# A change to a kernel

A Trainium2 kernel in raw Bass. Each change is traced through the code before it is run; then its result is given, and at the end why.

## The inputs

From the reference program:

~~~python
kernel_name = 'mk_metaformer_d2_conv_nhwc768_r4_fcccb0'
~~~

The reference program's inputs, by name, type and shape:

~~~text
x: float32 [8, 16, 16, 192]
L0_conv_qkv_w: float32 [576, 192]
L0_conv_qkv_b: float32 [576]
L0_conv_proj_w: float32 [192, 192]
L0_conv_proj_b: float32 [192]
L0_conv_rel_pos_h: float32 [27, 16]
L0_conv_rel_pos_w: float32 [27, 16]
L0_ffn_Wg: float32 [192, 8]
L0_ffn_bg: float32 [8]
L0_ffn_W1: float32 [8, 192, 768]
L0_ffn_b1: float32 [8, 768]
L0_ffn_W2: float32 [8, 768, 192]
L0_ffn_b2: float32 [8, 192]
L1_conv_qkv_w: float32 [144, 48]
L1_conv_proj_w: float32 [192, 192]
L1_conv_proj_b: float32 [192]
L1_ffn_gate_w: float32 [8, 192]
L1_ffn_w1: float32 [8, 192, 768]
L1_ffn_b1: float32 [8, 768]
L1_ffn_w2: float32 [8, 768, 192]
L1_ffn_b2: float32 [8, 192]
~~~

## The kernel

This version passes the check below. Parts that the changes do not touch are left out, as marked.

~~~python
from contextlib import ExitStack
import concourse.bass as bass
from concourse import mybir
F32 = mybir.dt.float32
F32R = mybir.dt.float32r
BF16 = mybir.dt.bfloat16
F16 = mybir.dt.float16
I32 = mybir.dt.int32
ALU = mybir.AluOpType
ACT = mybir.ActivationFunctionType
AX = mybir.AxisListType
P = 128
IMGS, SIDE, C = 8, 16, 192
PIX = SIDE * SIDE
T = IMGS * PIX
TILES = T // P
KC = 96
BLKS = 4
BT = T // BLKS
TPB = BT // P
NEG = -float(2 ** 30)
WS, NH, HD = 14, 12, 16
WA = WS * WS
WAH = WA // 2
# ... lines 25 to 27 left out
NB = 2 * NB1
PADS = 240
HG = 6
# ... lines 31 to 42 left out
DIL = (1, 2, 3)
GRP, GCH = 4, C // 4
SPU = 8
E, F, FT = 8, 768, 768 // P
SLOTS = 42
MT = (2 * T - E) // P + E
KA, KB = P, C - P
W1C, W2C = 2 * F, FT * C
LN_EPS = (1e-6, 1e-5, 1e-6, 1e-5)
def build(nc, a, out):
    ctx = ExitStack()
    with ctx:
        def sb(name, shape, dt=F32):
            return ctx.enter_context(nc.sbuf_tensor(name, shape, dt))
        def sem(name):
            return ctx.enter_context(nc.semaphore(name))
        def dram(name, shape):
            return nc.dram_tensor(name, shape, F32, kind="Internal").ap()
        qd = dram("qd", [BLKS, QDROWS, NH, BT])
# ... lines 62 to 68 stand in the diff
        xnT_v = xnT[0:KC, :].rearrange("p (k t) -> p k t", k=2)
        xn = sb("xn", [P, 2, TPB, C])
# ... lines 71 to 77 stand in the diff
        bg = [sb(f"bg{l}", [P, E]) for l in range(2)]
        b1s = [sb(f"b1s{l}", [P, E * FT]) for l in range(2)]
        bqk0 = sb("bqk0", [P, 3])
        stats = sb("stats", [P, BLKS, TPB, 6])
# ... lines 82 to 87 left out
        qq = sb("qq", [P, 6144], F32R)
        kk = sb("kk", [P, 6144], F32R)
        pk = sb("pk", [P, NH, PADS], F32R)
# ... lines 91 to 97 left out
        rt = sb("rt", [P, 2816])
# ... lines 99 to 101 left out
        ROUTE_STEPS = [0]
        ps = ctx.enter_context(nc.psum_tensor("ps", [P, 8, 512], F32))
        at = 0
        CST, CST_AT = {}, {}
# ... lines 106 to 109 left out
        ident = CST["ident"]
        trib, iotb, onesb, iotsb = (CST[n].bitcast(BF16) for n in ("tri", "iot", "ones", "slots"))
        maskb = CST["mask"].bitcast(BF16).rearrange("p (h n) -> p h n", h=2)
        def ar(word, shape, parts=P):
            n = 1
            for s in shape:
                n *= s
            v = arena[0:parts, word:word + n]
            names = "abcd"[:len(shape)]
            if len(shape) > 1:
                v = v.rearrange(f"p ({' '.join(names)}) -> p {' '.join(names)}",
                                **{k: s for k, s in zip(names, shape)})
            return v
        def xt_(word, shape, parts=P):
            n = 1
            for s in shape:
                n *= s
            v = xnT[0:parts, word:word + n]
            names = "abcd"[:len(shape)]
            if len(shape) > 1:
                v = v.rearrange(f"p ({' '.join(names)}) -> p {' '.join(names)}",
                                **{k: s for k, s in zip(names, shape)})
            return v
# ... lines 133 to 170 left out
        def s_(name):
            if name not in S:
                S[name] = sem(name)
            return S[name]
# ... lines 175 to 179 left out
        first, rest = range(1), range(1, BLKS)
# ... lines 181 to 269 left out
        def nx_copy(act, l, b):
# ... lines 271 to 276 left out
            for half in range(2):
                cols = slice(half * BT // 2, (half + 1) * BT // 2)
                nc.scalar.activation(xnTb[b % 2][:, :, cols], ps[0:KC, u:u + 2, cols], ACT.Copy)\
                    .then_inc(s_("nx_copied"), 1)
        def router_logits(pe, l, b, lo=0, hi=TPB):
# ... lines 282 to 290 left out
        def window_pieces(s):
            rest = s[:, 2 * WA:BT].rearrange("p (i n) -> p i n", i=2)
            return (s[:, 0:2 * WA].rearrange("p (i y x) -> p i y x", i=2, x=WS),
                    rest[:, :, 0:NBD].rearrange("p i (y x) -> p i y x", x=SIDE - WS),
                    rest[:, :, NBD:NB1].rearrange("p i (y x) -> p i y x", x=WS))
        def natural_pieces(s):
            v = s.rearrange("p (i y x) -> p i y x", i=2, y=SIDE)
            return v[:, :, 0:WS, 0:WS], v[:, :, :, WS:SIDE], v[:, :, WS:SIDE, 0:WS]
        ST, SM, PV, MISC = 0, 2, 5, 6
# ... lines 300 to 307 left out
        def misc_uses():
# ... lines 309 to 313 left out
            for b in range(BLKS):
                def at(s, slot):
# ... lines 316 to 338 left out
        FULL, EMPTIED, BEFORE, BANK = {}, {}, {}, {}
# ... lines 340 to 345 left out
        for kind, b, start, end in sorted(misc_uses(), key=lambda use: use[2]):
            if start < len(FRONT):
                bank = start % 8
            else:
                bank = min((MISC, MISC + 1), key=lambda k: busy[k][0])
# ... lines 351 to 359 left out
        def stores(kind):
            lo, hi = slice(0, H0), slice(H0, NH)
# ... lines 362 to 382 left out
        def attn0_sync(sp):
            def load(b, cc):
                G = b * CPB + cc
                if b:
                    sp.wait_ge(s_("st_done"), (G - CPB + 1) * HC * UNITS)
                else:
                    sp.wait_ge(s_("k_rows"), cc + 1)
                sp.wait_ge(s_(f"kept_a{b}"), 8 * 16)
                if cc >= 2:
                    sp.wait_ge(s_(f"kept_b{b}"), 8 * 16)
                hs = slice(cc * HC, (cc + 1) * HC)
                for r, lo, hi in ((0, 0, 32), (R_DUP, 0, HD), (R_REL2, 32, QLO), (R_LO, QLO, QDROWS)):
                    sp.dma_start(q0[r:r + hi - lo, cc].bitcast(F32), qd[b, lo:hi, hs]).then_inc(s_(f"chunk_in{cc}"), 16)
                for r, lo in ((R_HI, 0), (R_DUP, HD), (R_LO, 0)):
                    sp.dma_start(k0[r:r + HD, cc].bitcast(F32), kd[b, lo:lo + HD, hs]).then_inc(s_(f"chunk_in{cc}"), 16)
# ... lines 398 to 420 left out
        def attn0_pool(pool):
# ... lines 422 to 425 left out
            def heads_split(kind, b):
                m = int(kind[1])
                pool.wait_ge(s_(EMPTIED[kind, b][0]), EMPTIED[kind, b][1])
                if m < 2:
                    rows = P if m == 0 else P // 2
# ... lines 431 to 471 left out
        def attn0_vector(v):
# ... lines 473 to 486 left out
            def values(b, g):
                v.wait_ge(s_("misc_full"), FULL[f"v{g}", b])
                bank, hs = BANK[f"v{g}", b], slice(g * HG, (g + 1) * HG)
                bias = bv0[:].rearrange("p (h c) -> p h c", c=HD)[:, hs]
                nc.vector.tensor_tensor(v0[b % 2][0:WAH, 0:4, hs, 0:HD],
                                        ps[0:WAH, bank, 0:4 * KC].rearrange("p (k h c) -> p k h c", k=4, c=HD),
                                        bias[0:WAH].unsqueeze(1).broadcast_to([WAH, 4, HG, HD]), ALU.add)
                nc.vector.tensor_tensor(v0[b % 2][0:NB, 4, hs, 0:HD],
                                        ps[0:NB, bank, 4 * KC:5 * KC].rearrange("p (h c) -> p h c", c=HD),
                                        bias[0:NB], ALU.add).then_inc(s_("dve_emptied"), 1)
# ... lines 497 to 546 left out
            for b in range(BLKS):
                for s in range(STEPS):
                    H = b * NH + s
# ... lines 550 to 562 left out
        def attn0_tensor(pe):
# ... lines 564 to 599 left out
            def values(b, g):
                bank_free(pe, f"v{g}", b)
                for k in range(5):
                    rows = NB if k == 4 else WAH
                    for kc in range(2):
                        last = mm(ps[0:rows, BANK[f"v{g}", b], k * KC:(k + 1) * KC],
                                  xnTb[b % 2][:, kc, k * WAH:k * WAH + rows],
                                  wv0[:, kc, g * KC:(g + 1) * KC], start=kc == 0, stop=kc == 1)
                last.then_inc(s_("misc_full"), 1)
# ... lines 609 to 625 left out
            def scores(H, u):
                b, cc, j = H // NH, H // HC % CPB, H % HC
                if j == 0 and u == 0:
                    pe.wait_ge(s_(f"nm_in{cc}"), (b + 1) * 16)
                n = H * UNITS + u
                bank = ST + n % 2
                if n >= 2:
                    pe.wait_ge(s_("exp_done"), n - 1)
                q, k, p_ = q0[0:R_MAX + 1, cc, j], k0[0:R_MAX + 1, cc, j], pk[0:R_MAX + 1, cc * HC + j]
                if u < 2:
                    for c in range(2):
                        at = u * WA + c * WAH
                        last = mm(ps[0:WAH, bank, c * WA:(c + 1) * WA], k[:, at:at + WAH], q[:, u * WA:(u + 1) * WA],
                                  start=True, stop=True)
                else:
                    rhs = q[:, 2 * WA:BT]
                    mm(ps[0:NB, bank, 0:NB], k[:, 2 * WA:BT], rhs, start=True, stop=True)
                    for c in range(2):
                        last = mm(ps[0:NB, bank, (c + 1) * NB:(c + 2) * NB], p_[:, c * NB:(c + 1) * NB], rhs,
                                  start=True, stop=True)
                last.then_inc(s_("st_done"), 1)
# ... lines 647 to 795 left out
            for b in range(BLKS):
                for s in range(STEPS):
                    H = b * NH + s
# ... lines 799 to 817 left out
        def attn0_scalar(act):
            def exponentials(H, u):
                n = H * UNITS + u
                act.wait_ge(s_("st_done"), n + 1)
                if H >= EXPS and u == 0:
                    act.wait_ge(s_("pv_done"), (H - EXPS) // HP + 1)
                if u < 2:
                    e = nc.scalar.activation(pa[H % EXPS][0:WAH, u], ps[0:WAH, ST + n % 2, 0:2 * WA], ACT.Exp)
                else:
                    e = nc.scalar.activation(pb[H % EXPS][0:NB],
                                             ps[0:NB, ST + n % 2, 0:3 * NB].rearrange("p (c n) -> p c n", c=3), ACT.Exp)
                e.then_inc(s_("exp_done"), 1)
# ... lines 830 to 833 left out
            def round_heads(b, m):
# ... lines 835 to 837 left out
                bank = BANK[f"t{m}", b]
# ... lines 839 to 841 left out
            def copy_relative(b, m):
                rows = H0 * WS if m < 2 else P - HD // 2
# ... lines 844 to 910 left out
            for b in range(BLKS):
                for s in range(STEPS):
                    H = b * NH + s
# ... lines 914 to 926 left out
        RANKS, TOTALS, TABLES, PIECE = 5, 6, 7, 8
        DOWN, XT = 6, 7
        TRIPS = MT // 3
        COLS = 2 * TILES
# ... lines 931 to 962 left out
        def moe_vector(v, l):
            vec = nc.vector
            at = [0]
# ... lines 966 to 976 left out
            logits, masked, shifted, place, ex = (tmp(TILES, E) for _ in range(5))
# ... lines 978 to 982 left out
            pos, row, tile_, place_, slab = (tmp(COLS) for _ in range(5))
# ... lines 984 to 986 left out
            count = [l * ROUTE_STEPS[0]]
# ... lines 988 to 1001 left out
            for k, (src, value) in enumerate(((logits, top), (masked, second))):
# ... lines 1003 to 1007 left out
                if k == 0:
                    vec.tensor_tensor(shifted, logits, per_token(top), ALU.subtract).then_inc(s_("shifted"), 1)
# ... lines 1010 to 1012 left out
            vec.tensor_copy(totb[:], ps[:, TOTALS, 0:2].unsqueeze(2).broadcast_to([P, 2, P])).then_inc(s_("totals_out"), 1)
# ... lines 1014 to 1017 left out
            step(vec.tensor_tensor(below, CST["lt"].rearrange("p (a b) -> p a b", a=E),
                                   tiles.unsqueeze(1).broadcast_to([P, E, E]), ALU.mult))
# ... lines 1020 to 1031 left out
            def rows_hot(i):
                cs = slice(i * PIECE, (i + 1) * PIECE)
                return vec.tensor_tensor(rowhot[:, cs], iotb.unsqueeze(1).broadcast_to([P, PIECE, P]),
                                         place_[:, cs].unsqueeze(2).broadcast_to([P, PIECE, P]), ALU.is_equal)
            vec.tensor_tensor(ids, iotsb.unsqueeze(1).broadcast_to([P, COLS, SLOTS]),
                              slab.unsqueeze(2).broadcast_to([P, COLS, SLOTS]), ALU.is_equal).then_inc(s_("tilehot"), 1)
# ... lines 1038 to 1049 left out
            vec.tensor_scalar(gidx[:], table, -1.0, 0.0, ALU.add, ALU.max).then_inc(s_("routed"), 1)
# ... lines 1051 to 1068 left out
            n0 = l * MT
# ... lines 1070 to 1073 left out
            def result(n, trip, r):
                e = v.value_load(te[0:1, bass.ds(n - n0, 1)], min_val=0, max_val=E - 1)
                v.wait_ge(s_("down_done"), n + 1 + 2)
                v.wait_ge(s_(f"scattered{r}"), (trip + l * TRIPS) * 16)
                vec.tensor_tensor(ys[r], ps[:, DOWN, 0:C], b2s[:, e, :], ALU.add).then_inc(s_("y_ready"), 1)
# ... lines 1079 to 1093 left out
            v.wait_ge(s_("te_ready"), l + 1)
            for r in range(2):
                expert_weights(n0 + r, 0, r, False)
# ... lines 1097 to 1102 stand in the diff
                    if k:
                        v.wait_ge(s_("first_added"), l * BLKS + b + 1)
                    for t in range(b * TPB, (b + 1) * TPB):
                        last = vec.scalar_tensor_tensor(x_sb[:, t], yt[:, t, k], gw[:, k, t:t + 1], x_sb[:, t],
                                                        ALU.mult, ALU.add)
                    last.then_inc(s_("combined" if k else "first_added"), 1)
                if l == 0 and b % 2:
                    v.wait_ge(s_("combined"), b + 1)
                    ln_attn1(v, b // 2)
        def moe_tensor(pe, l):
            n0 = l * MT
            mm = nc.tensor.matmul
# ... lines 1115 to 1130 left out
            for h in range(2):
                last = mm(ps[:, RANKS, 0:COLS * E + E], totb[:, h], maskb[:, h], start=False, stop=h == 1,
                          skip_group_check=True)
# ... lines 1134 to 1147 left out
            def down(n, r):
                e = pe.value_load(te[0:1, bass.ds(n - n0, 1)], min_val=0, max_val=E - 1)
                pe.wait_ge(s_("hid_ready"), n + 1)
                pe.wait_ge(s_("y_ready"), n)
                for f in range(FT):
                    last = mm(ps[:, DOWN, 0:C], hidT[r][:, f, :], w2s[:, e, f, :], start=f == 0, stop=f == FT - 1)
                last.then_inc(s_("down_done"), 1)
            def body(trip, r, first, last_):
# ... lines 1156 to 1158 left out
                for f in range(FT):
                    mm(hidden(r, f), wcura[r][:, f * P:(f + 1) * P], xgT[:, 0, :], start=f < 2, stop=False,
                       skip_group_check=True)
                for f in range(FT):
                    rows = slice(f % 2 * KB, (f % 2 + 1) * KB)
# ... lines 1164 to 1174 left out
            down(n0 + MT - 1, 2)
        def moe_scalar(act, l):
            for b in (BLKS - 1,) if l == 0 else range(BLKS):
                nx_copy(act, l, b)
# ... lines 1179 to 1184 stand in the diff
                e = act.value_load(te[0:1, bass.ds(n - l * MT, 1)], min_val=0, max_val=E - 1)
                act.wait_ge(s_("up_done"), n + 1)
                act.wait_ge(s_("down_done"), n)
# ... lines 1188 to 1195 left out
        def moe_pool(pool, l):
# ... lines 1197 to 1200 left out
            def gather(n, r):
                nc.gpsimd.tensor_copy(gcur[:, r:r + 1], gidx[:, bass.ds(n - n0, 1)]).then_inc(s_("gcur_ready"), 1)
# ... lines 1203 to 1207 left out
            def scatter(n, r):
                pool.wait_ge(s_("y_ready"), n + 1)
                held(2, n)
                nc.gpsimd.tensor_copy(scur[:, r:r + 1], sidx[:, bass.ds(n - n0, 1)]).then_inc(s_("scur_ready"), 1)
# ... lines 1212 to 1216 left out
            n0 = l * MT
            for b in range(BLKS):
# ... lines 1219 to 1223 left out
                rows = xnd[l][b * BT:(b + 1) * BT].rearrange("(t p) c -> p t c", p=P)
                for cols, src in ((slice(0, C), slice(0, C)), (slice(C, 2 * P), slice(KA, C))):
                    pool.dma_start(rows[:, :, cols], normed(1, b)[:, :, src]).then_inc(s_(f"xn_kept{b % 2}"), 16)
# ... lines 1227 to 1231 left out
            def body(trip, r, first, last):
# ... lines 1233 to 1236 left out
                    gather(n + 3, r)
                if not first:
                    scatter(n - 1, (r - 1) % 3)
# ... lines 1240 to 1311 stand in the diff
            sp.wait_ge(s_("y1_out"), 16 * 12)
            flat = y1d.rearrange("s n c -> (s n c)").rearrange("(t p c) -> p t c", p=P, c=C)
            for b in range(BLKS):
# ... lines 1315 to 1418 stand in the diff
                u = b % 2 * 2
                nc.vector.tensor_tensor(xs, xs, ps[:, u:u + 2, 0:2 * C].rearrange("p h (t c) -> p h t c", t=2), ALU.add)\
                    .then_inc(s_("proj1_out"), 1)
                if b % 2:
# ... lines 1423 to 1459 stand in the diff
                    pe.wait_ge(s_("yT_ready"), b - 1)
                for k in range(2):
                    for j in range(TPB):
                        last = nc.tensor.transpose(ps[0:KC, 4 + b % 2 * 2 + k, j * P:(j + 1) * P],
                                                   yl[:, b * TPB + j, k * KC:(k + 1) * KC], ident)
# ... lines 1465 to 1477 stand in the diff
                if b < BLKS:
                    transpose(b)
                if b:
                    project(b - 1)
# ... lines 1482 to 1514 stand in the diff
                sp.dma_start(x_sb[:, b * TPB:(b + 1) * TPB, :],
                             a["x"].rearrange("(t p) c -> p t c", p=P)[:, b * TPB:(b + 1) * TPB, :])\
# ... lines 1517 to 1527 left out
            sp.dma_start(cpt[0:R_MAX + 1], a["cpad"][0:R_MAX + 1]).then_inc(s_("pad_in"), 16)
            sp.dma_start(kq[0:R_MAX + 1], a["kb0"]).then_inc(s_("pad_in"), 16)
# ... lines 1530 to 1536 stand in the diff
            moe_sync(sp, 0)
            attn1_sync(sp)
            moe_sync(sp, 1)
            for b in range(BLKS):
                sp.wait_ge(s_("combined"), BLKS + b + 1)
                sp.dma_start(out[b * BT:(b + 1) * BT].rearrange("(t p) c -> p t c", p=P),
                             x_sb[:, b * TPB:(b + 1) * TPB]).then_inc(s_("out"), 16)
            sp.wait_ge(s_("out"), 16 * BLKS)
        @block.vector
        def _(v):
# ... lines 1547 to 1549 left out
            nc.vector.tensor_scalar(keys, keys, HD ** -0.5, None, ALU.mult).then_inc(s_("wqk_ready"), 1)
            nc.vector.tensor_scalar(bqk0[P // 2:P, 1:2], bqk0[P // 2:P, 1:2], HD ** -0.5, None, ALU.mult)\
                .then_inc(s_("wqk_ready"), 1)
            nc.vector.tensor_scalar(bqk0[:, 2:3], bqk0[:, 2:3], HD ** -0.5, None, ALU.mult).then_inc(s_("wqk_ready"), 1)
# ... lines 1554 to 1558 left out
            nc.vector.tensor_scalar(kq[0:R_MAX + 1], kq[0:R_MAX + 1], HD ** -0.5, None, ALU.mult).then_inc(s_("pad_step"), 1)
# ... lines 1560 to 1562 left out
            nc.vector.tensor_tensor(kx[R_DUP:R_DUP + HD].bitcast(F32R), kq[R_DUP:R_DUP + HD], kx[R_DUP:R_DUP + HD],
                                    ALU.subtract).then_inc(s_("pad_step"), 1)
# ... lines 1565 to 1584 left out
        def _(act):
            attn0_scalar(act)
            moe_scalar(act, 0)
            attn1_scalar(act)
# ... lines 1589 to 1595 stand in the diff
            attn1_pool(pool)
            moe_pool(pool, 1)
INPUTS = ["x", "cst", "wqk0", "bqk0", "kb0", "cq", "ck", "cpad", "relh", "relw", "wv0", "bv0", "wqkv1", "wp0", "bp0", "wg0", "bg0",
# ... lines 1599 to 1606 left out
def layout(i):
# ... lines 1608 to 1611 left out
    def halves(w):
        return np.ascontiguousarray(w.reshape(2, KC, -1).transpose(1, 0, 2))
    def rows(b):
        return np.ascontiguousarray(np.broadcast_to(b.reshape(1, -1), (P, b.size)))
    w, b = i["L0_conv_qkv_w"], i["L0_conv_qkv_b"]
    cols = np.r_[0:H0 * HD, H0 * HD:C, C + H0 * HD:2 * C, C:C + H0 * HD]
# ... lines 1618 to 1624 left out
    for name, r in (("relh", i["L0_conv_rel_pos_h"]), ("relw", i["L0_conv_rel_pos_w"])):
        t = np.zeros((H0, HD, WS, H0, WS), f)
        for h in range(H0):
            for q in range(WS):
                for k in range(WS):
# ... lines 1630 to 1636 stand in the diff
    o["wqkv1"] = wd.reshape(KC, 3, KC)
    o["wg0"], o["bg0"] = halves(i["L0_ffn_Wg"]), rows(i["L0_ffn_bg"])
    o["wg1"], o["bg1"] = halves(i["L1_ffn_gate_w"].T), np.zeros((P, E), f)
# ... lines 1640 to 1659 left out
    py, px = np.divmod(np.arange(WA), WS)
# ... lines 1661 to 1664 left out
    edge = SIDE - WS
# ... lines 1666 to 1676 left out
    col = np.arange(2 * TILES * E)
# ... lines 1678 to 1685 left out
        np.eye(P, dtype=f), np.tile((E - e).astype(f), (P, 1)), np.tile((e[None, :] < e[:, None]).astype(f).reshape(-1), (P, 1)),
# ... lines 1687 to 1704 left out
~~~

## The check

Each version is built for the chip and then run in the instruction-level simulator with its race detector on. The run must end, and the outputs must be finite and agree with the reference within bounds. A version can fail by a data race, a semaphore race, a deadlock, NaN or inf, wrong values, a read of memory that it has not written, or a refusal by the build. The simulator fills memory that was never written with NaN and refuses most reads of bytes that still belong to an earlier tile.

## Change 1, to the kernel above

~~~diff
--- before.py
+++ after.py
@@ -62,7 +62,7 @@
         kd = dram("kd", [BLKS, 2 * HD, NH, BT])
         xnd = [dram(f"xnd{l}", [T, 2 * P]) for l in range(2)]
         yd = [dram(f"yd{l}", [2 * T, C]) for l in range(2)]
-        qkvd = dram("qkvd", [SPU * 3 * len(DIL), GRP, HD, PIX])
+        qkvd = dram("qkvd", [3 * len(DIL), HD, SPU, GRP, PIX])
         y1d = dram("y1d", [GRP * len(DIL) * SPU, PIX, HD])
         x_sb = sb("x_sb", [P, TILES, C])
         xnT = sb("xnT", [P, 4096])
@@ -71,7 +71,6 @@
         cst = sb("cst", [P, a["cst"].shape[1]])
         wv0 = sb("wv0", [KC, 2, C])
         wp = [sb(f"wp{l}", [KC + 1, 2, C]) for l in range(2)]
-        bp1 = sb("bp1", [P, C])
         bv0 = sb("bv0", [P, C])
         wqkv1 = sb("wqkv1", [KC, 3, KC])
         wg = [sb(f"wg{l}", [KC, 2, E]) for l in range(2)]
@@ -1097,6 +1096,8 @@
             gathered(n0)
             tripled(v, body)
             result(n0 + MT - 1, TRIPS - 1, 2)
+            if l == 0:
+                clear_columns(v)
             for b in range(BLKS):
                 v.wait_ge(s_(f"y_in{b}"), 16 * (l + 1))
                 for k in range(2):
@@ -1179,6 +1180,8 @@
             act.wait_ge(s_("shifted"), l + 1)
             nc.scalar.activation(rt[:, 4 * TILES * E:5 * TILES * E], rt[:, 2 * TILES * E:3 * TILES * E], ACT.Exp)\
                 .then_inc(s_("exp_gates"), 1)
+            if l == 0:
+                clear_edges(act)
             nc.scalar.activation(credit[0:1, 8:9], credit[0:1, 0:1], ACT.Gelu)
             def body(trip, r, first, last):
                 n = l * MT + trip * 3 + r
@@ -1240,72 +1243,93 @@
             tripled(pool, body)
             scatter(n0 + MT - 1, 2)
         QR = SIDE // 4
-        SLOTS1 = 10
-        QKV_STEPS = 24
         QPIX = QR * SIDE
+        QKV_UNITS = 12
         NEIGH = [(dy, dx) for dx in (0, -1, 1) for dy in (-1, 0, 1)]
         NN = len(NEIGH)
+        LAST_FIRST = range(len(DIL) - 1, -1, -1)
+        TERMS = 6
+        def position(i):
+            return len(DIL) - 1 - i
         def halo(d):
             return QR + 2 * d
         def columns(d, dx):
             return max(0, -dx * d), SIDE - d * abs(dx)
-        k1, v1 = [], []
+        k1, v1, k_edges = [], [], []
         at1 = 0
-        for views in (k1, v1):
-            for d in DIL:
-                views.append(ar(at1, [HD, halo(d), SIDE]))
-                at1 += HD * halo(d) * SIDE
-        halos = at1
-        q1 = [ar(at1 + i * HD * QPIX, [HD, QR, SIDE]) for i in range(3)]
-        at1 += 3 * HD * QPIX
-        stage = ar(at1, [SLOTS1, 2, PIX], KC)
-        acc = [ar(at1 + i * QPIX * HD, [QPIX * HD]) for i in range(3)]
-        prod = [xn[:, :, :, :].rearrange("p u t c -> p (u t c)")[:, 0:HD * QPIX], ar(at1 + SLOTS1 * BT, [HD * QPIX]),
-                xt_(2 * HD * QPIX, [HD * QPIX]), xt_(3 * HD * QPIX, [HD * QPIX])]
+        for d in DIL:
+            n = HD * halo(d) * SIDE
+            for views, home in ((k1, kk), (v1, qq)):
+                rows_ = home[:, at1:at1 + n].rearrange("p (c y x) -> p c y x", c=HD, x=SIDE)
+                views.append(rows_.bitcast(F32))
+                k_edges += [rows_[0:32, :, 0:d, :], rows_[96:P, :, QR + d:QR + 2 * d, :]]
+            at1 += n
+        q_home = [pk[:, :, :].rearrange("p h n -> p (h n)").bitcast(F32)[:, k * HD * QPIX:(k + 1) * HD * QPIX] for k in range(2)]
+        q_home.append(xn[:, :, :, :].rearrange("p u t c -> p (u t c)")[:, 0:HD * QPIX])
+        q1 = [home.rearrange("p (c y x) -> p c y x", c=HD, x=SIDE) for home in q_home]
+        stage = ar(0, [QKV_UNITS, GRP * PIX], KC)
+        prod = ar(QKV_UNITS * GRP * PIX, [NN, HD, QPIX])
+        term = [ar(k * HD * QPIX, [HD, QPIX]) for k in range(TERMS)]
+        second_term = ar(TERMS * HD * QPIX, [HD, QPIX])
+        acc = [ar((TERMS + 1 + i) * HD * QPIX, [QPIX * HD]) for i in range(3)]
         yl = xt_(0, [TILES, C])
         sc = [rt[:, i * NN * QPIX:(i + 1) * NN * QPIX] for i in range(3)]
         mx1 = rt[:, 3 * NN * QPIX:3 * NN * QPIX + QPIX]
         sm1 = [rt[:, 3 * NN * QPIX + (1 + i) * QPIX:3 * NN * QPIX + (2 + i) * QPIX] for i in range(3)]
-        yT = [rt[0:KC, u * 2 * BT:(u + 1) * 2 * BT].rearrange("p (k n) -> p k n", k=2) for u in range(2)]
-        def store_qkv(eng, pool, phase):
-            for t in range(phase * 8, phase * 8 + 8):
-                image, u, pair = t // 12, t % 12 // 2, t % 2
-                for g in range(2):
-                    if ((2 * t + g) % 3 == 2) != pool:
-                        continue
-                    n = image * 36 + u * 6
-                    eng.wait_ge(s_("qkv_staged"), t + 3)
-                    eng.dma_start(qkvd[n:n + 6, 2 * pair + g], stage[:, t % SLOTS1, g])\
-                        .then_inc(s_(f"qkv_out{int(pool)}{phase}"), 16)
-        def wait_for_qkv(eng, phase):
-            by_pool = sum(k % 3 == 2 for k in range(phase * 16, phase * 16 + 16))
-            eng.wait_ge(s_(f"qkv_out0{phase}"), 16 * (16 - by_pool))
-            eng.wait_ge(s_(f"qkv_out1{phase}"), 16 * by_pool)
+        yT = [rt[0:KC + 1, u * 2 * BT:(u + 1) * 2 * BT].rearrange("p (k n) -> p k n", k=2) for u in range(2)]
+        SCORES, SUMS = ((6, 7), (0, 1), (4, 5)), (2, 6, 0)
+        def unit_of(t):
+            phase, k = t // 8, t // 2 % 4
+            u = (2 - phase) * 4 + k
+            return u // 6, u % 6
+        def units_of(phase):
+            for k in range(4):
+                u = (2 - phase) * 4 + k
+                n0 = u * 6
+                cuts = sorted({n0, n0 + 6} | {n for n in range(n0 + 1, n0 + 6) if n % SPU == 0})
+                for lo, hi in zip(cuts, cuts[1:]):
+                    yield 4 * phase + k, lo, hi, lo - n0
+        STORES = [len(list(units_of(p))) for p in range(3)]
+        def store_qkv(eng, phase):
+            for unit, lo, hi, row in units_of(phase):
+                eng.wait_ge(s_("qkv_staged"), 2 * unit + 2)
+                to = qkvd[lo // SPU, :, lo % SPU:lo % SPU + hi - lo].rearrange("c b g x -> b c (g x)")
+                eng.dma_start(to, stage[row * HD:(row + hi - lo) * HD, unit]).then_inc(s_(f"qkv_out{phase}"), 16)
+        def load_qkv(eng, i, t):
+            d = DIL[i]
+            dst = (q1, k1, v1)[t]
+            src = qkvd[i * 3 + t].rearrange("c b g x -> (b g) c x")
+            edge = d if t else 0
+            for quarter in range(4):
+                lo = max(0, quarter * QR - edge)
+                hi = min(SIDE, (quarter + 1) * QR + edge)
+                row = lo - (quarter * QR - edge)
+                to = dst[i][quarter * 32:(quarter + 1) * 32, :, row:row + hi - lo, :]
+                eng.dma_start(to.rearrange("p c y x -> p c (y x)"), src[:, :, lo * SIDE:hi * SIDE])\
+                    .then_inc(s_(f"{'qkv'[t]}_in{i}"), 16)
+        def clear_edges(act):
+            zero = CST["lt"][:, 0:1]
+            for edge in k_edges:
+                parts = edge.shape[0]
+                nc.scalar.activation(edge, zero[0:parts].unsqueeze(2).unsqueeze(3).broadcast_to(list(edge.shape)), ACT.Copy)\
+                    .then_inc(s_("edges_clear"), 1)
+        def clear_columns(v):
+            rows_ = prod.rearrange("p n c (y x) -> p n (c y) x", x=SIDE)
+            d = max(DIL)
+            nc.vector.memset(rows_[:, 3:6, :, 0:d], 0.0)
+            nc.vector.memset(rows_[:, 6:9, :, SIDE - d:SIDE], 0.0)
         def attn1_sync(sp):
-            def load(i):
-                d = DIL[i]
-                for t, name, dst in ((0, "qk", q1), (1, "qk", k1), (2, "v", v1)):
-                    n = (i * 3 + t) * SPU
-                    src = qkvd[n:n + SPU].rearrange("b g c x -> (b g) c x")
-                    edge = d if t else 0
-                    for quarter in range(4):
-                        lo = max(0, quarter * QR - edge)
-                        hi = min(SIDE, (quarter + 1) * QR + edge)
-                        row = lo - (quarter * QR - edge)
-                        to = dst[i][quarter * 32:(quarter + 1) * 32, :, row:row + hi - lo, :]
-                        sp.dma_start(to.rearrange("p c y x -> p c (y x)"), src[:, :, lo * SIDE:hi * SIDE])\
-                            .then_inc(s_(f"{name}_in{i}"), 16)
-            store_qkv(sp, False, 0)
-            store_qkv(sp, False, 1)
-            sp.wait_ge(s_("halo_zero"), 2)
-            wait_for_qkv(sp, 0)
-            load(0)
-            store_qkv(sp, False, 2)
-            for i in (1, 2):
-                wait_for_qkv(sp, i)
-                load(i)
-            for i in range(3):
-                sp.wait_ge(s_("acc_ready"), i + 1)
+            store_qkv(sp, 0)
+            sp.wait_ge(s_("edges_clear"), len(k_edges))
+            sp.wait_ge(s_("qkv_out0"), 16 * STORES[0])
+            load_qkv(sp, 2, 1)
+            load_qkv(sp, 2, 2)
+            for i in (1, 0):
+                sp.wait_ge(s_(f"qkv_out{position(i)}"), 16 * STORES[position(i)])
+                for t in range(3):
+                    load_qkv(sp, i, t)
+            for i in LAST_FIRST:
+                sp.wait_ge(s_("acc_ready"), position(i) + 1)
                 for quarter in range(4):
                     dst = y1d.rearrange("(g i b) (q n) c -> i q b g (n c)", i=3, b=SPU, q=4)[i, quarter]
                     sp.dma_start(dst, acc[i][quarter * 32:(quarter + 1) * 32]).then_inc(s_("y1_out"), 16)
@@ -1315,104 +1339,100 @@
                 sp.dma_start(yl[:, b * TPB:(b + 1) * TPB], flat[:, b * TPB:(b + 1) * TPB])\
                     .then_inc(s_(f"yl_in{b}"), 16)
         def attn1_pool(pool):
-            pool.wait_ge(s_("y_ready"), MT)
-            nc.gpsimd.memset(ar(halos // 2, [halos // 2]), 0.0).then_inc(s_("halo_zero"), 1)
             for turn in range(2):
                 ln_power(pool, 2, range(2 * turn, 2 * turn + 2))
-            pool.wait_ge(s_("combined"), BLKS)
-            nc.gpsimd.memset(ar(0, [halos // 2]), 0.0).then_inc(s_("halo_zero"), 1)
-            for phase in range(3):
-                store_qkv(pool, True, phase)
-            pool.wait_ge(s_("halo_zero"), 2)
-            pool.wait_ge(s_("xn_ready"), 2 * BLKS)
-            for b in range(BLKS):
-                xs = x_sb[:, b * TPB:(b + 1) * TPB, :]
-                nc.gpsimd.tensor_tensor(xs, xs, bp1[:].unsqueeze(1).broadcast_to([P, TPB, C]), ALU.add)\
-                    .then_inc(s_("x_bias"), 1)
-            for i in range(3):
-                pool_values(pool, i)
-        def value_product(ops, i, n, to):
-            (dy, dx), d = NEIGH[n], DIL[i]
-            x0, w = columns(d, dx)
-            o = to.rearrange("p (y x c) -> p y x c", c=HD, x=SIDE)[:, :, x0:x0 + w, :]
-            weight = sc[i][:, n * QPIX:(n + 1) * QPIX].rearrange("p (y x) -> p y x", x=SIDE)[:, :, x0:x0 + w]
-            val = v1[i][:, :, d + dy * d:d + dy * d + QR, x0 + dx * d:x0 + dx * d + w]
-            return ops.tensor_tensor(o, val.rearrange("p c y x -> p y x c"),
-                                     weight.unsqueeze(3).broadcast_to([P, QR, w, HD]), ALU.mult)
-        def pool_values(pool, i):
-            pool.wait_ge(s_("norm"), 3 * (i + 1))
-            pool.wait_ge(s_(f"v_in{i}"), 4 * 16)
-            for n in range(NN):
-                m = i * NN + n
-                if i < 2:
-                    if m >= 2:
-                        pool.wait_ge(s_("pv_sum"), m - 1)
-                    value_product(nc.gpsimd, i, n, prod[2 + m % 2]).then_inc(s_("pv_pool"), 1)
-                elif n % 3 == 2:
-                    pool.wait_ge(s_("pv_sum"), 2 * NN + n // 3 * 2)
-                    value_product(nc.gpsimd, i, n, prod[3]).then_inc(s_("pv_pool"), 1)
-        def vector_values(v):
-            v.wait_ge(s_("v_in2"), 4 * 16)
-            for col in range(3):
-                to = prod[0 if col % 2 == 0 else 2]
-                if col:
-                    v.wait_ge(s_("pv_sum"), 2 * NN + col - 1)
-                    v.wait_ge(s_("pv_vector"), col)
-                value_product(nc.vector, 2, 3 * col, to).then_inc(s_("pair"), 1)
-                value_product(nc.vector, 2, 3 * col + 1, prod[1]).then_inc(s_("pair"), 1)
-                v.wait_ge(s_("pair"), 2 * col + 2)
-                x0, w = columns(DIL[2], NEIGH[3 * col][1])
-                a_, b_ = (t.rearrange("p (y x) -> p y x", y=QR)[:, :, x0 * HD:(x0 + w) * HD] for t in (to, prod[1]))
-                nc.vector.tensor_tensor(a_, a_, b_, ALU.add).then_inc(s_("pv_vector"), 1)
+            pool.wait_ge(s_("edges_clear"), len(k_edges))
+            pool.wait_ge(s_("qkv_out0"), 16 * STORES[0])
+            load_qkv(pool, 2, 0)
+            store_qkv(pool, 1)
+            store_qkv(pool, 2)
         def attn1_vector(v):
-            def product(i, n):
+            vec = nc.vector
+            def shifted(t, i, n):
                 d, (dy, dx) = DIL[i], NEIGH[n]
                 x0, w = columns(d, dx)
-                o = prod[n % 2].rearrange("p (c y x) -> p c y x", c=HD, x=SIDE)[:, :, :, x0:x0 + w]
-                key = k1[i][:, :, d + dy * d:d + dy * d + QR, x0 + dx * d:x0 + dx * d + w]
-                if n >= 2 or i:
-                    v.wait_ge(s_("qk_sum"), i * NN + n - 1)
-                nc.vector.tensor_tensor(o, q1[i][:, :, :, x0:x0 + w], key, ALU.mult).then_inc(s_("qk_prod"), 1)
-            def channel_sum(i, n):
+                return t[i][:, :, d + dy * d:d + dy * d + QR, x0 + dx * d:x0 + dx * d + w]
+            def in_columns(t, i, n):
                 x0, w = columns(DIL[i], NEIGH[n][1])
-                src = prod[n % 2].rearrange("p (c y x) -> p y x c", c=HD, x=SIDE)[:, :, x0:x0 + w, :]
-                o = sc[i][:, n * QPIX:(n + 1) * QPIX].rearrange("p (y x) -> p y x", x=SIDE)[:, :, x0:x0 + w]
-                v.wait_ge(s_("qk_prod"), i * NN + n + 1)
-                nc.vector.tensor_reduce(o, src, AX.X, ALU.add).then_inc(s_("qk_sum"), 1)
+                return t.rearrange("p c (y x) -> p c y x", x=SIDE)[:, :, :, x0:x0 + w]
+            def products(i, col):
+                pos = position(i)
+                if col == 0:
+                    v.wait_ge(s_(f"q_in{i}"), 4 * 16)
+                    v.wait_ge(s_(f"k_in{i}"), 4 * 16)
+                if pos:
+                    v.wait_ge(s_("qk_sum"), 3 * (pos - 1) + col + 1)
+                x0, w = columns(DIL[i], NEIGH[3 * col][1])
+                for n in range(3 * col, 3 * col + 3):
+                    last = vec.tensor_tensor(in_columns(prod[:, n], i, n), q1[i][:, :, :, x0:x0 + w], shifted(k1, i, n), ALU.mult)
+                last.then_inc(s_("qk_prod"), 1)
             def by_neighbour(s):
                 return s.rearrange("p (n x) -> p n x", n=NN)
             def scores(i):
-                v.wait_ge(s_(f"qk_in{i}"), 8 * 16)
-                for n in range(NN + 1):
-                    if n < NN:
-                        product(i, n)
-                    if n:
-                        channel_sum(i, n - 1)
-                v.wait_ge(s_("qk_sum"), (i + 1) * NN)
-                nc.vector.tensor_reduce(mx1, sc[i].rearrange("p (n x) -> p x n", n=NN), AX.X, ALU.max)\
-                    .then_inc(s_("soft"), 1)
-                v.wait_ge(s_("soft"), i + 1)
-                nc.vector.tensor_tensor(by_neighbour(sc[i]), by_neighbour(sc[i]),
-                                        mx1.unsqueeze(1).broadcast_to([P, NN, QPIX]), ALU.subtract)\
-                    .then_inc(s_("sc_ready"), 1)
+                pos = position(i)
+                v.wait_ge(s_("sc_copied"), pos + 1)
+                vec.tensor_reduce(mx1, sc[i].rearrange("p (n x) -> p x n", n=NN), AX.X, ALU.max).then_inc(s_("soft"), 1)
+                v.wait_ge(s_("soft"), pos + 1)
+                vec.tensor_tensor(by_neighbour(sc[i]), by_neighbour(sc[i]), mx1.unsqueeze(1).broadcast_to([P, NN, QPIX]),
+                                  ALU.subtract).then_inc(s_("sc_ready"), 1)
             def weights(i):
-                v.wait_ge(s_("ex_ready"), i + 1)
-                nc.vector.tensor_reduce(sm1[i], sc[i].rearrange("p (n x) -> p x n", n=NN), AX.X, ALU.add)\
-                    .then_inc(s_("norm"), 1)
-                v.wait_ge(s_("norm"), 3 * i + 1)
-                nc.vector.reciprocal(sm1[i], sm1[i]).then_inc(s_("norm"), 1)
-                v.wait_ge(s_("norm"), 3 * i + 2)
-                nc.vector.tensor_tensor(by_neighbour(sc[i]), by_neighbour(sc[i]),
-                                        sm1[i].unsqueeze(1).broadcast_to([P, NN, QPIX]), ALU.mult)\
-                    .then_inc(s_("norm"), 1)
-                v.wait_ge(s_("norm"), 3 * i + 3)
-            nc.vector.memset(rt[:, 0:3 * NN * QPIX], 0.0).then_inc(s_("sc_zero"), 1)
-            v.wait_ge(s_("sc_zero"), 1)
-            for i in range(3):
-                scores(i)
-                weights(i)
-            vector_values(v)
-            v.wait_ge(s_("x_bias"), BLKS)
+                pos = position(i)
+                v.wait_ge(s_("ex_ready"), pos + 1)
+                vec.tensor_reduce(sm1[i], sc[i].rearrange("p (n x) -> p x n", n=NN), AX.X, ALU.add).then_inc(s_("norm"), 1)
+                v.wait_ge(s_("norm"), 3 * pos + 1)
+                vec.reciprocal(sm1[i], sm1[i]).then_inc(s_("norm"), 1)
+                v.wait_ge(s_("norm"), 3 * pos + 2)
+                vec.tensor_tensor(by_neighbour(sc[i]), by_neighbour(sc[i]), sm1[i].unsqueeze(1).broadcast_to([P, NN, QPIX]),
+                                  ALU.mult).then_inc(s_("norm"), 1)
+                v.wait_ge(s_("norm"), 3 * pos + 3)
+            def value_product(i, n, to):
+                x0, w = columns(DIL[i], NEIGH[n][1])
+                weight = sc[i][:, n * QPIX:(n + 1) * QPIX].rearrange("p (y x) -> p y x", x=SIDE)[:, :, x0:x0 + w]
+                return vec.tensor_tensor(in_columns(to, i, n), shifted(v1, i, n),
+                                         weight.unsqueeze(1).broadcast_to([P, HD, QR, w]), ALU.mult)
+            made, pairs = [0], [0]
+            def next_term():
+                m = made[0]
+                made[0] += 1
+                if m >= TERMS:
+                    v.wait_ge(s_("pv_sum"), m - TERMS + 1)
+                return term[m % TERMS]
+            def values(i):
+                v.wait_ge(s_(f"v_in{i}"), 4 * 16)
+                if position(i) == 0:
+                    for phase in range(3):
+                        v.wait_ge(s_(f"qkv_out{phase}"), 16 * STORES[phase])
+                    for n in range(NN):
+                        value_product(i, n, next_term()).then_inc(s_("pv_term"), 1)
+                    return
+                for col in range(3):
+                    a_ = next_term()
+                    if pairs[0]:
+                        v.wait_ge(s_("pv_term"), made[0] - 2)
+                    value_product(i, 3 * col, a_)
+                    value_product(i, 3 * col + 1, second_term).then_inc(s_("pair"), 1)
+                    pairs[0] += 1
+                    v.wait_ge(s_("pair"), pairs[0])
+                    vec.tensor_tensor(in_columns(a_, i, 3 * col), in_columns(a_, i, 3 * col), in_columns(second_term, i, 3 * col),
+                                      ALU.add).then_inc(s_("pv_term"), 1)
+                    value_product(i, 3 * col + 2, next_term()).then_inc(s_("pv_term"), 1)
+            for i in (2, 1):
+                for col in range(3):
+                    products(i, col)
+            scores(2)
+            products(0, 0)
+            weights(2)
+            values(2)
+            products(0, 1)
+            products(0, 2)
+            scores(1)
+            weights(1)
+            values(1)
+            scores(0)
+            weights(0)
+            values(0)
+            for u in range(2):
+                vec.memset(rt[KC:KC + 1, u * 2 * BT:u * 2 * BT + BT], 1.0).then_inc(s_("y_ones"), 1)
             for b in range(BLKS):
                 v.wait_ge(s_("proj1_mm"), b + 1)
                 xs = x_sb[:, b * TPB:(b + 1) * TPB, :].rearrange("p (h t) c -> p h t c", h=2)
@@ -1423,37 +1443,53 @@
                     v.wait_ge(s_("proj1_out"), b + 1)
                     ln_moe(v, 1, range(b - 1, b + 1))
         def attn1_tensor(pe):
+            mm = nc.tensor.matmul
             for b in range(BLKS):
                 ln_transpose(pe, b)
-            with pe.Fori(0, 2) as image:
-                for u in range(6):
-                    for pair in range(2):
-                        pe.wait_ge(s_("tp_free"), 2 * pair + 2)
-                        pe.wait_ge(s_("qkv_staged"), image * 12 + u * 2 + pair + 1)
-                        for g in range(2):
-                            last = nc.tensor.matmul(ps[0:KC, 4 + pair, g * PIX:(g + 1) * PIX], wqkv1[:, u % 3, :],
-                                                    xnT_v[:, u // 3, bass.ds((2 * pair + g) * BT + image * PIX, PIX)],
-                                                    start=True, stop=True)
-                        last.then_inc(s_("qkv_mm"), 1)
-            def add_product(i, dx, source, first, last_):
-                x0, w = columns(DIL[i], dx)
-                for half in range(2):
-                    src = source.rearrange("p (h y n) -> p h y n", h=2, y=2)[:, half, :, x0 * HD:(x0 + w) * HD]
-                    dst = ps[:, i % 2 * 2 + half, :].rearrange("p (y n) -> p y n", y=2)[:, :, x0 * HD:(x0 + w) * HD]
-                    last = nc.tensor.matmul(dst, ident, src, start=first, stop=last_, skip_group_check=True)
-                last.then_inc(s_("pv_sum"), 1)
-            for i in range(2):
-                for n, (dy, dx) in enumerate(NEIGH):
-                    m = i * NN + n
-                    pe.wait_ge(s_("pv_pool"), m + 1)
-                    add_product(i, dx, prod[2 + m % 2], n == 0, n == NN - 1)
-            pe.wait_ge(s_("acc_ready"), 1)
-            for col in range(3):
-                dx = NEIGH[3 * col][1]
-                pe.wait_ge(s_("pv_vector"), col + 1)
-                add_product(2, dx, prod[0 if col % 2 == 0 else 2], col == 0, False)
-                pe.wait_ge(s_("pv_pool"), 2 * NN + col + 1)
-                add_product(2, dx, prod[3], False, col == 2)
+            for t in range(2 * QKV_UNITS):
+                image, u = unit_of(t)
+                pair = t % 2
+                if t < 2:
+                    pe.wait_ge(s_("tp_free"), 2 * pair + 2)
+                else:
+                    pe.wait_ge(s_("qkv_staged"), t - 1)
+                for g in range(2):
+                    at = (2 * pair + g) * BT + image * PIX
+                    last = mm(ps[0:KC, 4 + pair, g * PIX:(g + 1) * PIX], wqkv1[:, u % 3, :], xnT_v[:, u // 3, at:at + PIX],
+                              start=True, stop=True)
+                last.then_inc(s_("qkv_mm"), 1)
+            def channel_sums(i):
+                pos = position(i)
+                if pos == 2:
+                    pe.wait_ge(s_("qkv_staged"), 2 * QKV_UNITS)
+                for col in range(3):
+                    pe.wait_ge(s_("qk_prod"), 3 * pos + col + 1)
+                    to = ps[:, SCORES[pos][col // 2], col % 2 * 3 * QPIX:(col % 2 + 1) * 3 * QPIX]
+                    for c in range(HD):
+                        last = mm(to.rearrange("p (n x) -> p n x", n=3), ident, prod[:, 3 * col:3 * col + 3, c, :],
+                                  start=c == 0, stop=c == HD - 1)
+                    last.then_inc(s_("qk_sum"), 1)
+            made = [0]
+            def neighbour_sums(i):
+                pos = position(i)
+                terms = [n // 3 for n in range(NN)] if pos == 0 else [n // 2 for n in range(6)]
+                for k, col in enumerate(terms):
+                    m = made[0]
+                    made[0] += 1
+                    pe.wait_ge(s_("pv_term"), m + 1)
+                    x0, w = columns(DIL[i], NEIGH[3 * col][1])
+                    for half in range(2):
+                        cs = slice(half * HD // 2, (half + 1) * HD // 2)
+                        src = term[m % TERMS][:, cs].rearrange("p c (y x) -> p (c y) x", x=SIDE)[:, :, x0:x0 + w]
+                        dst = ps[:, SUMS[pos] + half, :].rearrange("p (r x) -> p r x", x=SIDE)[:, :, x0:x0 + w]
+                        last = mm(dst, ident, src, start=k == 0, stop=k == len(terms) - 1, skip_group_check=True)
+                    last.then_inc(s_("pv_sum"), 1)
+            channel_sums(2)
+            channel_sums(1)
+            neighbour_sums(2)
+            channel_sums(0)
+            neighbour_sums(1)
+            neighbour_sums(0)
             def transpose(b):
                 pe.wait_ge(s_(f"yl_in{b}"), 16)
                 if b >= 2:
@@ -1465,13 +1501,15 @@
                 last.then_inc(s_("yl_mm"), 1)
             def project(b):
                 pe.wait_ge(s_("yT_ready"), b + 1)
-                pe.wait_ge(s_("acc_ready"), 3)
+                if b < 2:
+                    pe.wait_ge(s_("y_ones"), b + 1)
+                    pe.wait_ge(s_("acc_ready"), 3)
                 if b >= 2:
                     pe.wait_ge(s_("proj1_out"), b - 1)
                 for j in range(TPB):
                     for k in range(2):
                         last = nc.tensor.matmul(ps[:, b % 2 * 2 + j // 2, j % 2 * C:(j % 2 + 1) * C],
-                                                yT[b % 2][:, k, j * P:(j + 1) * P], wp[1][0:KC, k, :],
+                                                yT[b % 2][0:KC + 1 - k, k, j * P:(j + 1) * P], wp[1][0:KC + 1 - k, k, :],
                                                 start=k == 0, stop=k == 1)
                 last.then_inc(s_("proj1_mm"), 1)
             for b in range(BLKS + 1):
@@ -1482,33 +1520,44 @@
         def attn1_scalar(act):
             for b in range(BLKS):
                 ln_copy(act, b)
-            for t in range(QKV_STEPS):
-                if t in (SLOTS1, SLOTS1 + 8):
-                    wait_for_qkv(act, 0 if t == SLOTS1 else 1)
+            for t in range(2 * QKV_UNITS):
                 act.wait_ge(s_("qkv_mm"), t + 1)
-                nc.scalar.activation(stage[:, t % SLOTS1].rearrange("p g n -> p (g n)"), ps[0:KC, 4 + t % 2, :], ACT.Copy)\
+                nc.scalar.activation(stage[:, t // 2, t % 2 * BT:(t % 2 + 1) * BT], ps[0:KC, 4 + t % 2, :], ACT.Copy)\
                     .then_inc(s_("qkv_staged"), 1)
-            wait_for_qkv(act, 2)
-            for i in range(3):
-                act.wait_ge(s_("sc_ready"), i + 1)
+            def copy_scores(i):
+                pos = position(i)
+                for bank, cols, count in ((SCORES[pos][0], slice(0, 6 * QPIX), 2), (SCORES[pos][1], slice(6 * QPIX, NN * QPIX), 3)):
+                    act.wait_ge(s_("qk_sum"), 3 * pos + count)
+                    last = nc.scalar.activation(sc[i][:, cols], ps[:, bank, 0:cols.stop - cols.start], ACT.Copy)
+                last.then_inc(s_("sc_copied"), 1)
+            def exponentials(i):
+                act.wait_ge(s_("sc_ready"), position(i) + 1)
                 nc.scalar.activation(sc[i], sc[i], ACT.Exp, scale=HD ** -0.5).then_inc(s_("ex_ready"), 1)
-                if i:
-                    value_sums(act, i - 1)
-            value_sums(act, 2)
+            def value_sums(i):
+                pos = position(i)
+                act.wait_ge(s_("pv_sum"), (9, 15, 21)[pos])
+                u = SUMS[pos]
+                nc.scalar.activation(acc[i].rearrange("p (x c) -> p c x", c=HD),
+                                     ps[:, u:u + 2, :].rearrange("p u (c x) -> p (u c) x", x=QPIX), ACT.Copy)\
+                    .then_inc(s_("acc_ready"), 1)
+            copy_scores(2)
+            exponentials(2)
+            copy_scores(1)
+            value_sums(2)
+            exponentials(1)
+            copy_scores(0)
+            exponentials(0)
+            value_sums(1)
+            value_sums(0)
             for b in range(BLKS):
                 act.wait_ge(s_("yl_mm"), b + 1)
                 if b >= 2:
                     act.wait_ge(s_("proj1_mm"), b - 1)
                 u = 4 + b % 2 * 2
                 for k in range(2):
-                    for o, s in zip(window_pieces(yT[b % 2][:, k]), natural_pieces(ps[0:KC, u + k, :])):
+                    for o, s in zip(window_pieces(yT[b % 2][0:KC, k]), natural_pieces(ps[0:KC, u + k, :])):
                         last = nc.scalar.activation(o, s, ACT.Copy)
                 last.then_inc(s_("yT_ready"), 1)
-        def value_sums(act, i):
-            act.wait_ge(s_("pv_sum"), (i + 1) * NN if i < 2 else 2 * NN + 6)
-            u = i % 2 * 2
-            nc.scalar.activation(acc[i].rearrange("p (h n) -> p h n", h=2), ps[:, u:u + 2, :], ACT.Copy)\
-                .then_inc(s_("acc_ready"), 1)
         @block.sync
         def _(sp):
             def load_x(b):
@@ -1530,7 +1579,7 @@
             small = [(wv0[:], "wv0"), (bv0[:], "bv0"), (wqkv1[:], "wqkv1")]
             for l in range(2):
                 small += [(wp[l][0:KC], f"wp{l}"), (wg[l][:], f"wg{l}"), (bg[l][:], f"bg{l}"), (b1s[l][:], f"b1_{l}")]
-            small += [(wp[0][KC:KC + 1, 0], "bp0"), (bp1[:], "bp1")]
+            small += [(wp[0][KC:KC + 1, 0], "bp0"), (wp[1][KC:KC + 1, 0], "bp1")]
             for t, name in small:
                 sp.dma_start(t, a[name]).then_inc(s_("small_in"), 16)
             attn0_sync(sp)
@@ -1589,7 +1638,7 @@
             moe_scalar(act, 1)
         @block.gpsimd
         def _(pool):
-            for k, (name, n) in enumerate((("qkv_staged", 2), ("down_done", 2))):
+            for k, (name, n) in enumerate((("down_done", 2),)):
                 nc.gpsimd.memset(credit[0:1, k:k + 1], 0.0).then_inc(s_(name), n)
             attn0_pool(pool)
             moe_pool(pool, 0)
@@ -1630,7 +1679,7 @@
                     t[h, :, q, h, k] = r[q - k + WS - 1]
         o[name] = t.reshape(P, WS, H0 * WS)
     o["wp0"], o["bp0"] = halves(i["L0_conv_proj_w"].T), i["L0_conv_proj_b"].reshape(1, C)
-    o["wp1"], o["bp1"] = halves(i["L1_conv_proj_w"].T), rows(i["L1_conv_proj_b"])
+    o["wp1"], o["bp1"] = halves(i["L1_conv_proj_w"].T), i["L1_conv_proj_b"].reshape(1, C)
     wd = np.zeros((2, GCH, 2, 3 * GCH), f)
     for j in range(2):
         wd[j, :, j] = i["L1_conv_qkv_w"].T
~~~

### Trace

1. The hunks, in order.
 - `qkvd` becomes `[9, HD, SPU, GRP, PIX]`; `bp1` goes.
 - `moe_vector` gains `clear_columns`; `moe_scalar` gains `clear_edges`.
 - The attn1 layout moves: `k1` to `kk`, `v1` to `qq`, `q1` to `pk` and `xn`; `stage`, `prod`, `term`, `second_term`, `acc` in the arena; `yT` gets 97 rows.
 - New unit order, stores, loads and sync/pool streams.
 - Vector products, scores, weights and values are rewritten; score channel sums move to TensorE.
 - TensorE: QKV unrolled, `channel_sums`, `neighbour_sums`, and a projection with 97 rows for k=0.
 - ScalarE: staging without slot reuse, `copy_scores`, a new `value_sums`.
 - The `bp1` load goes to `wp[1][KC:KC+1, 0]`; the `qkv_staged` credit is removed; the `bp1` layout is one row.

2. Space. `k1` and `v1` each need 16·16·(6+8+10) = 6144 words, exactly `kk` and `qq`. Two `q1` take 2048 of the 12·240 = 2880 words in `pk`; the third takes 1024 of 1536 in `xn`. In the arena `stage` is 0..12288 and `prod` 12288..21504. The old `prod[1]` ended at 15360+5120+1024 = 21504, so the arena does not grow.

3. Do the QKV units carry the right data? `unit_of(0)` gives u=8, image 1, column 2, so n=48; phase 0 covers n=48..71, which is dilation index 2. Units 8 to 11 start at 48, 54, 60, 66 and cut at 56 and 64, giving 1+2+2+1 = 6 stores, so 96 counts. t=23 is u=3, n=18..23, index 0. `stage[:, t // 2, ...]` matches `4 * phase + k`, and each half holds two groups of 256. The store's three-dimensional DRAM side against 96 or fewer staged rows has the same element order, (b c) then pixels. In the load, b and g are adjacent in memory, so `(b g)` is one stride.

4. Bank reuse without the credit: t=0 and 1 wait `tp_free` 2 and 4; t=2 waits `qkv_staged` ≥ 1 for bank 4, and t=23 waits ≥ 22. The stores wait 2·unit+2, which is true with no credit. `credit[0:1, 0:1]` is still written, now by the `down_done` entry, so the Gelu warm-up has a source.

5. Could staging at words 0..12288 overwrite the gathered `yt` while Vector combines? The QKV matmuls follow all four `ln_transpose` calls on TensorE, and matmuls complete in program order; block 3's transposes follow its normalisation, after its combine. Closed, as far as `yt` sits there at all (its line is left out).

6. Are unwritten `prod` columns read? TensorE reads all 64 pixels. `clear_columns` zeroes columns 0..2 of neighbours 3..5 and 13..15 of 6..8. Index 2 (d=3) writes 3..15 and 0..12; then d=2 and d=1 widen into the zeros. Order 2, 1, 0 keeps each border zero, and a zero score agrees with the old `sc_zero` memset.

7. Halos: `k_edges` has 3·2·2 = 12 entries, matching the wait. Quarter 0 loads rows d..2d+3 and row block 0..d-1 is cleared; quarter 3 mirrors it. `lt[0]` is 0 < 0, so the source is zero. ScalarE writes SBUF partitions 0 or 96, legal. Sync and Pool wait `edges_clear` before loading, and Vector's `k_in`/`v_in` waits inherit that.

8. Does `clear_edges` hit live data in `kk` or `qq`? It runs after `shifted`, which follows router matmuls queued after all attention-0 scores on TensorE. Whether MoE places anything in those tensors is in left-out lines.

9. Does `clear_columns` hit live data? It touches 15360..21504 after `result(n0 + MT - 1, ...)`, which waits for all `down_done`, so hidden and weight reads by TensorE have ended. A last scatter from `ys` may still be in flight; the placement of `ys` is left out. No verdict can rest on it.

10. Cross-engine order. Vector: products 2, products 1 (waits `qk_sum` 1..3), scores 2, product (0,0) (`qk_sum` 4), weights 2, values 2. TensorE by then has done channel sums 2 and 1 and sits in `neighbour_sums(2)`, fed by `pv_term` 1..9. Vector's seventh term waits `pv_sum` 1, available. Then products (0,1),(0,2) feed `channel_sums(0)`. ScalarE's `value_sums(2)` at `pv_sum` 9 precedes `exponentials(1)`; `copy_scores(0)` needs `qk_sum` 9, available before `scores(0)`. `values(1)` needs only TensorE. No cycle appears.

11. Term counts: 9+6+6 = 21, matching `(9, 15, 21)`. Term m reuses slot m%6 after `pv_sum` m-5. For `second_term`, m=11 has made=12 and waits `pv_term` 10, which includes the add of term 9. m=15 waits 14, including the add of term 13. The in-place add waits `pair`.

12. Vector's `values(2)` waits all three `qkv_out` totals before writing terms over `stage`; `acc` at 7168..10240 follows through `pv_sum`. Closed for ScalarE's writes too.

13. PSUM. Scores use banks 6,7 / 0,1 / 4,5; sums 2,3 / 6,7 / 0,1. Bank 6 is rewritten at term 9, after `sc_copied` 1; bank 0 at term 15, after `sc_copied` 2. Banks 4,5 wait `qkv_staged` 24. ScalarE reads bank 6 only after two groups, while TensorE goes on in 7. The Trainium skill says `first_mm` clears bits across the bank, not data; column groups 0 and 1 run one after the other, so the finished group survives. `neighbour_sums` starts with dx=0, a full-bank write.

14. Layout: each half bank is 8 channels by 64 pixels, and `value_sums` writes (x c) order for `y1d`. A score bank group is 3·64 = 192 columns, two groups making 384 for the first copy.

15. Projection. `y_ones` writes partition 96, words 0..511 and 1024..1535, after Vector's last product; ScalarE writes partitions 0..95 only. `project(0)` and `(1)` wait `y_ones`, and blocks 2 and 3 reuse the row. `wp[1]` row 96 carries the bias for k=0 alone, so it is added once, replacing `x_bias`. `acc_ready` 3 for b<2 covers banks 0..3, later ones inherit it in queue order.

16. Loading `q1[2]` into `xn` follows `qkv_out0`, whose pair-1 units need every block's transpose. Later `ln_moe` writes follow Vector's own reads.

17. No printed line yields a fault. The riskiest new access is the partial-column `prod` read by TensorE, closed by `clear_columns` and the descending dilation order; the residual doubt is arena and `kk`/`qq` occupancy in MoE. The forecast is a pass.

Verdict before the run: it passes the check (chance of passing: 73 in 100).

### Result

The version passed the check. It also gave the right result on a Trainium2 chip.

## Why change 1 passed

A near version deadlocked:

~~~text
DeadlockException: Deadlock detected!
simulate(): machine quiescent with 57 timeline(s) still parked — deadlock:
  core 0 I-1750: parked on SemWait { wait: SyncWait { sync_type: semaphore, id: 212, ant_name: Some("paired"), wait_mode: sem_ge_imm, wait_value: Some(1), wait_reg: None }, receive_overhead_ns: 7 }
  core 0 I-353: parked on SemWait { wait: SyncWait { sync_type: semaphore, id: 156, ant_name: Some("acc_ready"), wait_mode: sem_ge_imm, wait_value: Some(2), wait_reg: None }, receive_overhead_ns: 0 }
[cut]
~~~

From that version to this one:

~~~diff
--- before.py
+++ after.py
@@ -1409,5 +1409,5 @@
                     a_ = next_term()
                     if pairs[0]:
-                        v.wait_ge(s_("paired"), pairs[0])
+                        v.wait_ge(s_("pv_term"), made[0] - 2)
                     value_product(i, 3 * col, a_)
                     value_product(i, 3 * col + 1, second_term).then_inc(s_("pair"), 1)
~~~

The two versions differ in the guard of the single `second_term` buffer. For each column of `values(1)` and `values(0)`, `value_product(i, 3 * col + 1, second_term)` rewrites it, and the previous column's in-place add still has to have read it. The guard is `v.wait_ge(s_("pv_term"), made[0] - 2)`.

Its counts hold. `values(2)` raises `pv_term` to 9. The first column of `values(1)` takes m=9, its add raises the count to 10 and its third product to 11. The second column takes m=11, so `made[0]` is 12 and the wait asks for 10, which is that add. The later waits ask for 12 (add of m=11), 14 (m=13) and so on.

The near version put `s_("paired")` in this one line. The printed increments are on `pair` and `pv_term`; none names `paired`. The message shows I-1750 parked on `paired` ≥ 1, which is `pairs[0]` at the second column of `values(1)`. Vector stops there, so `pv_sum` ends at 11 and `scores(0)` never raises `sc_ready` to 3. ScalarE stops at `exponentials(0)`, which waits for that 3, before it reaches `value_sums(1)`, whose 15 would not come either, and `acc_ready` stays at 1; I-353, likely SyncE's, is parked on `acc_ready` ≥ 2. The deciding rule comes from code and message: a wait needs increments under its own name that can reach its value. A chip run of the near version: not run.

The trace in hindsight. The forecast was right. Step 11 decided it: its counts (m=11 waits 10, m=15 waits 14) are those of the line that separates the two versions, though step 17 ranked the partial-column `prod` read as riskier.

One false statement stands in step 10: "`values(1)` needs only TensorE". It also waits `v_in1` ≥ 64, raised by SyncE's loads, and `pair` and `pv_term`, raised by Vector; the finding of no cycle survives. Step 14's "each half bank" holds only if read as the bank of each half: 8 channels by 64 pixels are 512 columns, a whole bank, as the "full-bank write" of step 13 has it.

Steps 5, 8 and 9 rested on left-out lines: where `yt` and `ys` sit, and what MoE keeps in `kk` and `qq`. The pass settles those doubts for the simulator, and the right result on the chip agrees.

To carry over. When a change reuses one scratch buffer across loop trips, check that the guarding wait names a semaphore that some line increments, and count by hand that its value includes the last reader's increment.
